# Issue order of the first- and second-layer matmuls on the tensor engine in the expert FFN's loop body and final trips

A Trainium2 kernel in raw Bass, reviewed for correctness before it was run.

## The reference

~~~python
import numpy as np
import jax
import jax.numpy as jnp
def _softmax(x, axis=-1):
    return jax.nn.softmax(x, axis=axis)
def _gelu(x):
    return jax.nn.gelu(x, approximate=True)
def _silu(x):
    return jax.nn.silu(x)
def _sigmoid(x):
    return jax.nn.sigmoid(x)
def _layernorm(x, axis=-1, eps=1e-05):
    m = jnp.mean(x, axis=axis, keepdims=True)
    v = jnp.var(x, axis=axis, keepdims=True)
    return (x - m) / jnp.sqrt(v + eps)
def _scatter_add(tgt, idx, src, axis=0):
    return tgt.at[idx].add(src)
def _segment_sum(src, seg, n):
    return jax.ops.segment_sum(src, seg, n)
kernel_name = 'mk_macaron_d1_jaxref_r8_023bc1'
def setup_inputs(seed: int=0):
    np.random.seed(seed)
    _w = jnp.asarray
    def _L0_attn_setup():
        import jax, jax.numpy as jnp
        import numpy as np
        KEY_DIM = 16
        key = jax.random.key(seed)
        k1, k2, k3, k4, k5 = jax.random.split(key, 5)
        B, N, D, H, KD, VD = (2, 256, 128, 16, 16, 64)
        return {'x': jax.random.normal(k1, (B, N, D), dtype=jnp.float32), 'query_proj': jax.random.normal(k2, (H, KD, D), dtype=jnp.float32) * 0.02, 'key_proj': jax.random.normal(k3, (H, KD, D), dtype=jnp.float32) * 0.02, 'value_proj': jax.random.normal(k4, (H, VD, D), dtype=jnp.float32) * 0.02, 'output_proj': jax.random.normal(k5, (D, H, VD), dtype=jnp.float32) * 0.02}
    _L0_attn_in = _L0_attn_setup()
    def _L0_ffn_setup():
        import jax, jax.numpy as jnp
        import numpy as np
        NS, L, H = (8, 256, 128)
        M, E, K = (512, 8, 2)
        EPS = 1e-09
        key = jax.random.key(seed)
        ks = jax.random.split(key, 5)
        s = 0.02
        return {'x': jax.random.normal(ks[0], (NS, L, H), jnp.float32), 'Wr': jax.random.normal(ks[1], (H, E), jnp.float32) * s, 'br': jnp.zeros((E,), jnp.float32), 'W1': jax.random.normal(ks[2], (E, H, M), jnp.float32) * s, 'b1': jnp.zeros((E, M), jnp.float32), 'W2': jax.random.normal(ks[3], (E, M, H), jnp.float32) * s, 'b2': jnp.zeros((E, H), jnp.float32)}
    _L0_ffn_in = _L0_ffn_setup()
    _d = {'L0_attn_x': _L0_attn_in['x'], 'L0_attn_query_proj': _L0_attn_in['query_proj'], 'L0_attn_key_proj': _L0_attn_in['key_proj'], 'L0_attn_value_proj': _L0_attn_in['value_proj'], 'L0_attn_output_proj': _L0_attn_in['output_proj'], 'L0_ffn_Wr': _L0_ffn_in['Wr'], 'L0_ffn_br': _L0_ffn_in['br'], 'L0_ffn_W1': _L0_ffn_in['W1'], 'L0_ffn_b1': _L0_ffn_in['b1'], 'L0_ffn_W2': _L0_ffn_in['W2'], 'L0_ffn_b2': _L0_ffn_in['b2']}
    _x0 = _d['L0_attn_x']
    _d['L0_attn_x'] = jax.random.normal(jax.random.fold_in(jax.random.key(seed), 1), (2, 1024, 128), dtype=_x0.dtype)
    del _x0
    return _d
def reference(L0_attn_x, L0_attn_query_proj, L0_attn_key_proj, L0_attn_value_proj, L0_attn_output_proj, L0_ffn_Wr, L0_ffn_br, L0_ffn_W1, L0_ffn_b1, L0_ffn_W2, L0_ffn_b2):
    def _L0_attn_ref(x, query_proj, key_proj, value_proj, output_proj):
        import jax, jax.numpy as jnp
        import numpy as np
        KEY_DIM = 16
        q = jnp.einsum('bnd,hkd->bnhk', x, query_proj)
        k = jnp.einsum('bnd,hkd->bnhk', x, key_proj)
        v = jnp.einsum('bnd,hvd->bnhv', x, value_proj)
        sim = jnp.einsum('bnkh,bmhk->bnhm', q, k)
        scale = jnp.asarray(1.0 / np.sqrt(KEY_DIM), dtype=sim.dtype)
        attn = jax.nn.softmax(sim * scale, axis=1)
        o = jnp.einsum('bnhm,bmhv->bnhv', attn, v)
        return jnp.einsum('bnhv,dhv->bnd', o, output_proj)
    def _L0_ffn_ref(x, Wr, br, W1, b1, W2, b2):
        import jax, jax.numpy as jnp
        import numpy as np
        NS, L, H = (8, 256, 128)
        M, E, K = (512, 8, 2)
        EPS = 1e-09
        ns, seq, h = x.shape
        flat = x.reshape(-1, h)
        logits = flat @ Wr + br
        probs = jax.nn.softmax(logits, axis=-1)
        vals, idx = jax.lax.top_k(probs, K)
        w = vals / (jnp.sum(vals, axis=-1, keepdims=True) + EPS)
        out_acc = jnp.zeros_like(flat)
        weight_acc = jnp.zeros((flat.shape[0],), flat.dtype)
        for e in range(E):
            we = jnp.sum(w * (idx == e), axis=-1)
            hmid = jax.nn.gelu(flat @ W1[e] + b1[e], approximate=False)
            y = hmid @ W2[e] + b2[e]
            out_acc = out_acc + we[:, None] * y
            weight_acc = weight_acc + we
        out = out_acc / (weight_acc[:, None] + EPS)
        return out.reshape(ns, seq, h)
    x = L0_attn_x
    x = x + 0.5 * _L0_ffn_ref(_layernorm(x, axis=-1), L0_ffn_Wr, L0_ffn_br, L0_ffn_W1, L0_ffn_b1, L0_ffn_W2, L0_ffn_b2)
    x = x + _L0_attn_ref(_layernorm(x, axis=-1), L0_attn_query_proj, L0_attn_key_proj, L0_attn_value_proj, L0_attn_output_proj)
    x = x + 0.5 * _L0_ffn_ref(_layernorm(x, axis=-1), L0_ffn_Wr, L0_ffn_br, L0_ffn_W1, L0_ffn_b1, L0_ffn_W2, L0_ffn_b2)
    return x
_drawn_inputs = setup_inputs
def setup_inputs(seed=0):
    import zlib
    import numpy as np
    out = dict(_drawn_inputs(seed))
    spreads = {'L0_ffn_br': (0.0, 0.1), 'L0_ffn_b1': (0.0, 0.469), 'L0_ffn_b2': (0.0, 0.1)}
    factors = {'L0_attn_query_proj': 8.0,
     'L0_attn_key_proj': 8.0,
     'L0_attn_value_proj': 8.0,
     'L0_attn_output_proj': 8.0}
    for name, (base, spread) in spreads.items():
        noise = np.random.default_rng([zlib.crc32(name.encode()), seed]).standard_normal(out[name].shape)
        drawn = base * np.exp(spread * noise) if base else spread * noise
        out[name] = jnp.asarray(drawn.astype(out[name].dtype))
    for name, factor in factors.items():
        out[name] = (out[name] * factor).astype(out[name].dtype)
    return out
~~~

## The kernel before

This version passed the check below.

Parts that the change does not touch are left out, as marked.

~~~python
import concourse.bass as bass
from concourse import mybir
from contextlib import ExitStack
F32 = mybir.dt.float32
F32R = mybir.dt.float32r
ALU = mybir.AluOpType
ACT = mybir.ActivationFunctionType
AX = mybir.AxisListType
P = 128
D = 128
B, N = 2, 1024
TOK = B * N
NT = TOK // P
GR = TOK // 512
TPG = NT // GR
E, M = 8, 512
MC = M // P
H, KD, VD = 16, 16, 64
MT = N // P
NP = H // 2
PAIRS = B * NP
STEPS = PAIRS * MT
ERING, VRING, SLOTS = 8, 4, 3
LEAD = 5
WARM = 5
LN_EPS = 1e-5
EPS = 1e-9
SCALE = float(KD) ** -0.5
C_ID, C_PRI = 0, P
C_W = P + E
def macaron_kernel(nc, x, cst, wqk, wv, wo, wr, br, w1, b1, w2, b2, out):
    ctx = ExitStack()
    with ctx:
        def sem(name):
            return ctx.enter_context(nc.semaphore(name))
        def sb(name, shape, dt, stack=ctx):
            return stack.enter_context(nc.sbuf_tensor(name, shape, dt))
        ps = ctx.enter_context(nc.psum_tensor("ps", [P, 8 * 512], F32))
        def bank(b, n=1):
            return ps[:, b * 512:(b + n) * 512]
        xt = sb("xt", [P, NT, D], F32)
        xhi = sb("xhi", [P, TOK], F32R)
        xlo = sb("xlo", [P, TOK], F32R)
        xn = sb("xn", [P, 2, TPG, D], F32)
        consts = sb("consts", [P, C_W], F32)
# ... lines 46 to 54 left out
        br_sb = sb("br_sb", [P, E], F32)
        b1_sb = sb("b1_sb", [P, 2, MC], F32)
        b2_sb = sb("b2_sb", [P, E], F32)
        w1raw = sb("w1raw", [P, 2, M], F32)
        w2raw = sb("w2raw", [P, 2, MC * D], F32)
        w1hi = sb("w1hi", [P, 2, M], F32R)
        w1lo = sb("w1lo", [P, 2, M], F32R)
        w2hi = sb("w2hi", [P, 2, MC * D], F32R)
        w2lo = sb("w2lo", [P, 2, MC * D], F32R)
        ffn = ExitStack()
        gb = sb("gb", [P, 2, TOK], F32, ffn)
# ... lines 66 to 74 left out
        col = sb("col", [P, 4, NT], F32, ffn)
        hhi = sb("hhi", [P, 2, MC, 512], F32R, ffn)
        xf = sb("xf", [P, TOK], F32, ffn)
        hlo = sb("hlo", [P, 2, MC, 512], F32R, ffn)
        ffn.close()
        att = ExitStack()
# ... lines 81 to 83 left out
        V = sb("V", [P, NT, H * VD], F32, att)
# ... lines 85 to 108 left out
        qkd = nc.dram_tensor("qk_parts", [2, H, KD, 2, TOK], F32, kind="Internal").ap()
        gd = [nc.dram_tensor(f"gates{f}", [P, P], F32, kind="Internal").ap() for f in range(2)]
# ... lines 111 to 115 left out
        s_w1hi = sem("s_w1hi")
        s_w1lo = sem("s_w1lo")
        s_fill = sem("s_fill")
        s_warm = sem("s_warm")
        s_out = sem("s_out")
        class Norm:
            def __init__(self, k, src):
# ... lines 123 to 132 left out
                self.hi = sem(f"n{k}_hi")
                self.lo = sem(f"n{k}_lo")
        norms = [Norm(0, None), Norm(1, acc), Norm(2, None), Norm(3, acc)]
        Y_BANKS = (4, 6, 7, 5)
# ... lines 137 to 140 left out
        def warm_pe():
            nc.tensor.matmul(bank(7), acc[:, 0:P], acc[:, 0:512], start=True, stop=True)
        def back_pe(pe, n, g):
            F = ffns[n.k // 2]
            pe.wait_ge(F.acc, A0 + GR * (E - 2) + g + 1)
            for t in range(TPG):
                at = (g * TPG + t) * P
                last = nc.tensor.transpose(bank(back_bank(n, g))[:, t * P:(t + 1) * P], n.src[:, at:at + P], ident)
            last.then_inc(n.back, 1)
        def finish_pe(pe, n, g):
            F = ffns[1]
            pe.wait_ge(F.acc, A0 + GR * (E - 3) + g + 1)
            for t in range(TPG):
                at = (g * TPG + t) * P
                nc.tensor.matmul(bank(back_bank(n, g))[:, t * P:(t + 1) * P], acc[:, at:at + P], ident, start=True, stop=False)
                if t == 0:
                    pe.wait_ge(F.scaled, S0 + GR * E)
                last = nc.tensor.matmul(bank(back_bank(n, g))[:, t * P:(t + 1) * P], ysc[:, (2 * GR - 1) % 2, t * P:(t + 1) * P],
                                        ident, start=False, stop=True)
            last.then_inc(n.back, 1)
        def residual_dve(dve, n, g):
# ... lines 162 to 165 left out
        def forward_pe(pe, n, g):
            pe.wait_ge(n.xn, g + 1)
            if g >= 2:
                pe.wait_ge(n.lo, g if n.k == 1 else g - 1)
            elif n.k == 1:
                pe.wait_ge(n.res, g + 1)
            for t in range(TPG):
                last = nc.tensor.transpose(bank(forward_bank(n, g))[:, t * P:(t + 1) * P], xn[:, g % 2, t, :], ident)
            last.then_inc(n.fwd, 1)
        def high_act(act, n, g):
            cols = slice(g * 512, (g + 1) * 512)
            act.wait_ge(n.fwd, g + 1)
            if n.k != 1:
                nc.scalar.activation(xf[:, cols], bank(forward_bank(n, g)), ACT.Copy).then_inc(n.x32, 1)
            nc.scalar.activation(xhi[:, cols], bank(forward_bank(n, g)), ACT.Copy).then_inc(n.hi, 1)
        def rstd_pool(pool, n, g):
            r = rstd[:, g * TPG:(g + 1) * TPG]
            pool.wait_ge(n.mv, g + 1)
            nc.gpsimd.tensor_scalar(r, mv[:, g * TPG:(g + 1) * TPG, 1], LN_EPS, None, ALU.add).then_inc(n.eps, 1)
            pool.wait_ge(n.eps, g + 1)
            nc.gpsimd.tensor_tensor(r, r, mhalf[:, :], ALU.pow).then_inc(n.rstd, 1)
        def statistics_dve(dve, n, g):
            if n.k == 0:
                dve.wait_ge(s_x[g], 16)
            else:
                dve.wait_ge(n.res, g + 1)
            for t in range(g * TPG, (g + 1) * TPG):
                last = nc.vector.bn_stats(stats[:, t, :], xt[:, t, :])
            last.then_inc(n.st, 1)
            dve.wait_ge(n.st, g + 1)
            for t in range(g * TPG, (g + 1) * TPG):
                last = nc.vector.bn_aggr(mv[:, t, :], stats[:, t, :])
            last.then_inc(n.mv, 1)
        def scaled_dve(dve, n, g):
            dve.wait_ge(n.rstd, g + 1)
            if g >= 2:
                dve.wait_ge(n.fwd, g - 1)
            for t in range(TPG):
                a = g * TPG + t
                last = nc.vector.tensor_scalar(xn[:, g % 2, t, :], xt[:, a, :], mv[:, a, 0:1], rstd[:, a:a + 1],
                                               ALU.subtract, ALU.mult)
            last.then_inc(n.xn, 1)
        def low_dve(dve, n, g):
            cols = slice(g * 512, (g + 1) * 512)
            dve.wait_ge(n.hi, g + 1)
            nc.vector.tensor_tensor(xlo[:, cols], bank(forward_bank(n, g)), xhi[:, cols].bitcast(F32),
                                    ALU.subtract).then_inc(n.lo, 1)
        class Ffn:
            def __init__(self, f, n, after):
                self.f, self.n, self.after = f, n, after
                self.logit = sem(f"f{f}_logit")
                self.sh = sem(f"f{f}_sh")
                self.ex = sem(f"f{f}_ex")
                self.lg = sem(f"f{f}_lg")
                self.chain = sem(f"f{f}_chain")
                self.g = sem(f"f{f}_g")
                self.gT = sem(f"f{f}_gT")
                self.gTs = sem(f"f{f}_gTs")
                self.gd = sem(f"f{f}_gd")
                self.whi = sem(f"f{f}_whi")
                self.wready = sem(f"f{f}_wready")
                self.h = sem(f"f{f}_h")
                self.gelu = sem(f"f{f}_gelu")
                self.hi = sem(f"f{f}_hi")
                self.lo = sem(f"f{f}_lo")
                self.y = sem(f"f{f}_y")
                self.scaled = sem(f"f{f}_scaled")
                self.gated = sem(f"f{f}_gated")
                self.acc = sem(f"f{f}_acc")
                self.w = [sem(f"f{f}_w{u}") for u in range(2)]
                self.gb = [sem(f"f{f}_gb{u}") for u in range(2)]
                self.b1 = [sem(f"f{f}_b1{u}") for u in range(2)]
        ffns = [Ffn(0, norms[0], norms[1]), Ffn(1, norms[2], norms[3])]
        Y0 = A0 = 2
        S0 = L0 = 4
        SKEW = 3
        ACT_HI = 2
        def load_expert(q, F, e, u):
            q.dma_start(w1raw[:, u, :], w1[bass.ds(e, 1), :, :].rearrange("a p n -> (a p) n")).then_inc(F.w[u], 16)
            q.dma_start(w2raw[:, u, :], w2[bass.ds(e, 1), :, :].rearrange("a p n -> (a p) n")).then_inc(F.w[u], 16)
        def load_gates(q, F, e, u):
            src = gd[F.f].rearrange("a b -> (a b)").rearrange("(e n) -> e n", e=E)[bass.ds(e, 1), :]
            q.dma_start(gb[:, u, :], src.broadcast_to([P, TOK])).then_inc(F.gb[u], 16)
        def load_bias(q, F, e, u):
            q.dma_start(b1_sb[:, u, :], b1[bass.ds(e, 1), :, :].rearrange("a p n -> (a p) n")).then_inc(F.b1[u], 16)
        def first_weights_sync(sp, F):
            for e in range(2):
                load_expert(sp, F, e, e)
                load_bias(sp, F, e, e)
        def first_weights_act(act, F):
            act.wait_ge(F.w[0], 32)
            high_weights(F, 0)
        def first_weights_pool(pool, F):
            pool.wait_ge(F.whi, 1)
            low_weights(F, 0)
        def first_high_act(act):
            act.wait_ge(ffns[0].w[0], 32)
            nc.scalar.activation(w1hi[:, 0, :], w1raw[:, 0, :], ACT.Copy).then_inc(s_w1hi, 1)
        def first_low_dve(dve):
            dve.wait_ge(s_w1hi, 1)
            nc.vector.tensor_tensor(w1lo[:, 0, :], w1raw[:, 0, :], w1hi[:, 0, :].bitcast(F32),
                                    ALU.subtract).then_inc(s_w1lo, 1)
        def second_high_act(act):
            nc.scalar.activation(w2hi[:, 0, :], w2raw[:, 0, :], ACT.Copy).then_inc(ffns[0].whi, 1)
        def second_low_pool(pool):
            pool.wait_ge(ffns[0].whi, 1)
            pool.wait_ge(s_w1lo, 1)
            nc.gpsimd.tensor_tensor(w2lo[:, 0, :], w2raw[:, 0, :], w2hi[:, 0, :].bitcast(F32),
                                    ALU.subtract).then_inc(ffns[0].wready, 1)
        def high_weights(F, u):
            nc.scalar.activation(w1hi[:, u, :], w1raw[:, u, :], ACT.Copy)
            nc.scalar.activation(w2hi[:, u, :], w2raw[:, u, :], ACT.Copy).then_inc(F.whi, 1)
        def low_weights(F, u):
            nc.gpsimd.tensor_tensor(w1lo[:, u, :], w1raw[:, u, :], w1hi[:, u, :].bitcast(F32), ALU.subtract)
            nc.gpsimd.tensor_tensor(w2lo[:, u, :], w2raw[:, u, :], w2hi[:, u, :].bitcast(F32),
                                    ALU.subtract).then_inc(F.wready, 1)
        def ffn_sync(sp, F):
            def weights(i):
                for u in range(2):
                    sp.wait_ge(F.wready, i * 2 + (u + 1))
                    load_expert(sp, F, i * 2 + (u + 2), u)
            weights(0)
            sp.wait_ge(F.gTs, 1)
            sp.dma_start(gd[F.f], gT[:, :]).then_inc(F.gd, 16)
            sp.wait_ge(F.gd, 16)
            for e in range(2):
                load_gates(sp, F, e, e)
            def refill(i):
                for u in range(2):
                    sp.wait_ge(F.gelu, i * 32 + 16 * (u + 1))
                    load_bias(sp, F, i * 2 + (u + 2), u)
                    if isinstance(i, int):
                        sp.wait_ge(F.gated, (GR + 1, 2 * GR)[u])
                    else:
                        sp.wait_ge(F.scaled, i * 8 + (S0 + 4 * (u + 1)))
                    load_gates(sp, F, i * 2 + (u + 2), u)
            refill(0)
            with sp.Fori(1, E // 2 - 1) as i:
                weights(i)
                refill(i)
        def ffn_units(eng, first, body, last):
            first()
            with eng.Fori(1, E // 2 - 1) as i:
                body(i)
            last(E // 2 - 1)
        def next_expert(i, s):
            return s % GR == 0 and not (isinstance(i, int) and i == E // 2 - 1 and s >= GR)
        def logits_pe(pe, F, g):
            pe.wait_ge(F.n.x32, g + 1)
            for t in range(g * TPG, (g + 1) * TPG):
                last = nc.tensor.matmul(bank(5)[:, t * E:(t + 1) * E], xf[:, t * P:(t + 1) * P], wr_sb[:, :],
                                        start=True, stop=True)
            last.then_inc(F.logit, 1)
        def ffn_pe(pe, F, outproj):
            n = F.n
            def hidden(i, s):
                u, tt = (s // GR) % 2, s % GR
                if F.f == 0 and isinstance(i, int) and i == 0 and s == 0:
                    pe.wait_ge(s_w1lo, 1)
                elif tt == 0:
                    pe.wait_ge(F.wready, i * 2 + (s // GR + 1))
                if isinstance(i, int) and i == 0 and s < GR:
                    pe.wait_ge(n.lo, tt + 1)
                for mc in range(MC):
                    if not (isinstance(i, int) and i == 0 and s == 0):
                        pe.wait_ge(F.lo, i * 32 + (4 * s + mc - 3 + L0))
                    w = slice(mc * P, (mc + 1) * P)
                    cols = slice(tt * 512, (tt + 1) * 512)
                    nc.tensor.matmul(bank(mc), w1lo[:, u, w], xhi[:, cols], start=True, stop=False)
                    nc.tensor.matmul(bank(mc), w1hi[:, u, w], xlo[:, cols], start=False, stop=False)
                    nc.tensor.matmul(bank(mc), w1hi[:, u, w], xhi[:, cols], start=False, stop=True).then_inc(F.h, 1)
            def output(i, s):
                u = s // GR
                pe.wait_ge(F.scaled, i * 8 + (s + S0 - 3))
                y = bank(Y_BANKS[s % 4])
                for mc in range(MC):
                    pe.wait_ge(F.lo, i * 32 + (4 * s + mc + 1 + L0))
                    w = slice(mc * D, (mc + 1) * D)
                    nc.tensor.matmul(y, w2lo[:, u, w], hhi[:, s % 2, mc, :], start=(mc == 0), stop=False)
                    nc.tensor.matmul(y, w2hi[:, u, w], hlo[:, s % 2, mc, :], start=False, stop=False)
                    last = nc.tensor.matmul(y, w2hi[:, u, w], hhi[:, s % 2, mc, :], start=False, stop=(mc == MC - 1))
                last.then_inc(F.y, 1)
            def first():
                if outproj:
                    outproj(0)
                    outproj(1)
                    forward_pe(pe, n, 0)
                    pe.wait_ge(n.res, 1)
                    outproj(2)
                    forward_pe(pe, n, 1)
                    pe.wait_ge(n.res, 2)
                    logits_pe(pe, F, 0)
                    logits_pe(pe, F, 1)
                    hidden(0, 0)
                    pe.wait_ge(n.res, 3)
                    outproj(3)
                    forward_pe(pe, n, 2)
                    hidden(0, 1)
                    pe.wait_ge(n.res, 4)
                else:
                    forward_pe(pe, n, 0)
                    warm_pe()
                    pe.wait_ge(s_cst, 48)
                    logits_pe(pe, F, 0)
                    forward_pe(pe, n, 1)
                    hidden(0, 0)
                    logits_pe(pe, F, 1)
                    hidden(0, 1)
                    forward_pe(pe, n, 2)
                    pe.wait_ge(F.wready, 1)
                output(0, 0)
                forward_pe(pe, n, 3)
                logits_pe(pe, F, 2)
                hidden(0, 2)
                logits_pe(pe, F, 3)
                output(0, 1)
                hidden(0, 3)
                output(0, 2)
                hidden(0, 4)
                pe.wait_ge(F.sh, 1)
                output(0, 3)
                hidden(0, 5)
                pe.wait_ge(F.g, 1)
                pe.wait_ge(F.scaled, S0 + 1)
                nc.tensor.transpose(bank(Y_BANKS[0])[:, 0:P], gte[:, :, :].rearrange("p e t -> p (e t)"),
                                    ident).then_inc(F.gT, 1)
                pe.wait_ge(F.gTs, 1)
                output(0, 4)
                for s in range(5, 2 * GR):
                    hidden(0, s + 1)
                    output(0, s)
            def body(i):
                for s in range(2 * GR):
                    hidden(i, s + 1)
                    output(i, s)
            def last(i):
                for s in range(2 * GR - 1):
                    hidden(i, s + 1)
                    if s >= 2 * GR - 3:
                        back_pe(pe, F.after, s - 2 * GR + 3)
                    output(i, s)
                if F.after.k == 1:
                    forward_pe(pe, F.after, 0)
                output(i, 2 * GR - 1)
            ffn_units(pe, first, body, last)
        def ffn_act(act, F):
            n = F.n
            def front(i, s):
                u = s // GR % 2
                if s % GR == 0:
                    act.wait_ge(F.b1[u], i * 16 + (s // (2 * GR) + 1) * 16)
                for mc in range(MC):
                    act.wait_ge(F.h, i * 32 + (4 * s + mc + 1))
                    if mc == ACT_HI:
                        act.wait_ge(F.y, i * 8 + (s + Y0 - 1))
                    if mc >= ACT_HI:
                        nc.scalar.activation(hhi[:, s % 2, mc, :], bank(mc), ACT.Gelu, bias=b1_sb[:, u, mc:mc + 1])
                    nc.scalar.activation(bank(mc), bank(mc), ACT.Gelu,
                                         bias=b1_sb[:, u, mc:mc + 1]).then_inc(F.gelu, 1)
            def back(i, s):
                if s % GR == 0:
                    u = (s // GR + 1) % 2
                    act.wait_ge(F.y, i * 8 + (s + Y0))
                    act.wait_ge(F.w[u], (i + (s // GR + 1) // 2) * 32 + 32)
                    high_weights(F, u)
            def first():
                high_act(act, n, 0)
                if F.f == 0:
                    second_high_act(act)
                high_act(act, n, 1)
                front(0, 0)
                high_act(act, n, 2)
                front(0, 1)
                back(0, 0)
                high_act(act, n, 3)
                front(0, 2)
                front(0, 3)
                act.wait_ge(F.sh, 1)
                nc.scalar.activation(ex[:, :, :], pr[:, :, :], ACT.Exp).then_inc(F.ex, 1)
                for s in range(3, 2 * GR):
                    front(0, s + 1)
                    back(0, s)
                    if s == 5 and F.f == 0:
                        att_weights_act(act)
            def body(i):
                for s in range(2 * GR):
                    front(i, s + 1)
                    back(i, s)
            def last(i):
                for s in range(2 * GR - 1):
                    front(i, s + 1)
                    if s == 0:
                        back(i, s)
            ffn_units(act, first, body, last)
        def ffn_pool(pool, F):
            def add(i, s):
                tt = s % GR
                pool.wait_ge(F.scaled, i * 8 + (s + 1 + S0))
                a = acc[:, tt * 512:(tt + 1) * 512]
                nc.gpsimd.tensor_tensor(a, a, ysc[:, s % 2, :], ALU.add).then_inc(F.acc, 1)
            def weights(i, s):
                if s % GR == GR - 2:
                    pool.wait_ge(F.whi, i * 2 + (s // GR + 3))
                    low_weights(F, s // GR)
            def gate_first(tt):
                if tt == 0:
                    pool.wait_ge(F.gb[0], 16)
                pool.wait_ge(F.scaled, S0 + tt + 1)
                a = acc[:, tt * 512:(tt + 1) * 512]
                nc.gpsimd.tensor_tensor(a, a, gb[:, 0, tt * 512:(tt + 1) * 512], ALU.mult).then_inc(F.gated, 1)
            def gate_second(s):
                tt = s % GR
                if tt == 0:
                    pool.wait_ge(F.gb[1], 16)
                pool.wait_ge(F.scaled, S0 + s + 1)
                y = ysc[:, s % 2, :]
                nc.gpsimd.tensor_tensor(y, y, gb[:, 1, tt * 512:(tt + 1) * 512], ALU.mult).then_inc(F.gated, 1)
            def first():
                pool.wait_ge(F.whi, 2)
                low_weights(F, 1)
                weights(0, 2)
                gate_first(0)
                pool.wait_ge(F.gated, 1)
                gate_second(4)
                pool.wait_ge(F.gated, 2)
                add(0, 4)
                for tt in range(1, GR):
                    gate_first(tt)
                for s in range(GR + 1, 2 * GR):
                    gate_second(s)
                    pool.wait_ge(F.gated, s + 1)
                    add(0, s)
                    weights(0, s)
                if F.f == 0:
                    att_weights_pool(pool)
            def body(i):
                for s in range(2 * GR):
                    add(i, s)
                    weights(i, s)
            def last(i):
                for s in range(2 * GR - F.f):
                    add(i, s)
                    if s == 5 and F.after.k == 1:
                        rstd_pool(pool, F.after, 0)
            ffn_units(pool, first, body, last)
        def marks_dve(dve, F):
            nc.vector.memset(mark[:, 0 + 4 * F.f:1 + 4 * F.f], 0.0).then_inc(F.scaled, S0)
            nc.vector.memset(mark[:, 1 + 4 * F.f:2 + 4 * F.f], 0.0).then_inc(F.acc, A0)
            nc.vector.memset(mark[:, 2 + 4 * F.f:3 + 4 * F.f], 0.0).then_inc(F.y, Y0)
            nc.vector.memset(mark[:, 3 + 4 * F.f:4 + 4 * F.f], 0.0).then_inc(F.lo, L0)
        def ffn_dve(dve, F):
            n = F.n
            def router():
                count = [0]
                def link(ins):
                    count[0] += 1
                    return ins.then_inc(F.chain, 1)
                def linked():
                    dve.wait_ge(F.chain, count[0])
                def over(t):
                    return t.unsqueeze(2).broadcast_to([P, NT, E])
                prio = priority.unsqueeze(1).broadcast_to([P, NT, E])
                dve.wait_ge(F.logit, GR)
                link(nc.vector.tensor_tensor(pr[:, :, :], bank(5)[:, 0:NT * E].rearrange("p (t e) -> p t e", e=E),
                                             br_sb[:, :].unsqueeze(1).broadcast_to([P, NT, E]), ALU.add))
                yield
                linked()
                link(nc.vector.tensor_reduce(col[:, 0, :], pr[:, :, :], AX.X, ALU.max))
                yield
                linked()
                nc.vector.tensor_tensor(pr[:, :, :], pr[:, :, :], over(col[:, 0, :]), ALU.subtract).then_inc(F.sh, 1)
                yield
                dve.wait_ge(F.sh, 1)
                link(nc.vector.scalar_tensor_tensor(gw[:, :, :], pr[:, :, :], 0.0, prio, ALU.is_equal, ALU.mult))
                for k in range(2):
                    one = pick[:, k, :, :]
                    yield
# ... lines 543 to 584 left out
            def chunks(i, s, part, gates=iter(()), links=0):
                for mc in part:
                    dve.wait_ge(F.gelu, i * 32 + (4 * s + mc + 1))
                    if mc < ACT_HI:
                        nc.vector.tensor_copy(hhi[:, s % 2, mc, :], bank(mc)).then_inc(F.hi, 1)
                        for _ in range(links):
                            next(gates, None)
                        dve.wait_ge(F.hi, i * 8 * ACT_HI + (ACT_HI * s + mc + 1))
                    nc.vector.tensor_tensor(hlo[:, s % 2, mc, :], bank(mc), hhi[:, s % 2, mc, :].bitcast(F32),
                                            ALU.subtract).then_inc(F.lo, 1)
                    for _ in range(links):
                        next(gates, None)
            def front(i, s, gates=iter(()), links=0):
                dve.wait_ge(F.y, i * 8 + (s + Y0 - 1))
                chunks(i, s, range(MC), gates, links)
            def back(i, s):
                u, tt = s // GR, s % GR
                dve.wait_ge(F.y, i * 8 + (s + 1 + Y0))
                if isinstance(i, int) and i == 0:
                    into = acc[:, tt * 512:(tt + 1) * 512] if s < GR else ysc[:, s % 2, :]
                    if s >= GR + 2:
                        dve.wait_ge(F.acc, s + A0 - 1 - GR)
                    nc.vector.tensor_scalar(into, bank(Y_BANKS[s % 4]), b2_sb[:, u:u + 1], None,
                                            ALU.add).then_inc(F.scaled, 1)
                    return
                if tt == 0:
                    dve.wait_ge(F.gb[u], i * 16 + 16)
                dve.wait_ge(F.acc, i * 8 + (s + A0 - 1 - GR))
                nc.vector.scalar_tensor_tensor(ysc[:, s % 2, :], bank(Y_BANKS[s % 4]), b2_sb[:, bass.ds(i * 2 + u, 1)],
                                               gb[:, u, tt * 512:(tt + 1) * 512], ALU.add,
                                               ALU.mult).then_inc(F.scaled, 1)
            def first():
                if n.k == 0:
# ... lines 618 to 661 left out
                dve.wait_ge(F.gT, 1)
                nc.vector.tensor_copy(gT[:, :], bank(Y_BANKS[0])[:, 0:P]).then_inc(F.gTs, 1)
                front(0, 5)
                back(0, 2)
# ... lines 666 to 724 left out
        VA, VALL = 16, 2 * NT
        UNITS = [(what, hg, g) for g in range(GR) for what in range(2) for hg in range(2)]
        PAIR_DMAS = 4
        FIRST = 12
        ST = 2 * 16
        HALF = len(UNITS) // B
        HEADS = 2 * STEPS
# ... lines 732 to 756 left out
        def att_sync(sp):
            def load_pair(k):
                b, p = divmod(k, NP)
                u = k % 2
                cols = slice(b * N, (b + 1) * N)
                queries = qkd[0, 2 * p:2 * p + 2, :, :, cols].rearrange("h k s n -> (h k s) n")
                for copy in range(2):
                    sp.dma_start(qs[copy:P:2, u, :].bitcast(F32), queries).then_inc(s_pair[u], 16)
                for part in range(2):
                    keys = qkd[1, 2 * p:2 * p + 2, :, part, cols].rearrange("h k n -> (h k) n")
                    sp.dma_start(ks[part:P:2, u, :].bitcast(F32),
                                 keys.unsqueeze(1).broadcast_to([2 * KD, 2, N])).then_inc(s_pair[u], 16)
            def stage(n):
                what, hg, g = UNITS[n]
                sp.wait_ge(s_qklo, n + 1)
                heads = slice(hg * 8, hg * 8 + 8)
                for part, st in enumerate((sthi, stlo)):
                    dst = qkd[what, heads, :, part, g * 512:(g + 1) * 512].rearrange("h k n -> (h k) n")
# ... lines 775 to 790 left out
        def att_pe(pe):
# ... lines 792 to 794 left out
            def queries(u):
                what, hg, g = UNITS[u]
                pe.wait_ge(n.lo, g + 1)
                if u == 1:
                    pe.wait_ge(ffns[0].scaled, S0 + GR * E)
                if u >= 2:
                    pe.wait_ge(s_qklo, u - 1)
                cols = slice(g * 512, (g + 1) * 512)
                w = slice((what * 2 + hg) * P, (what * 2 + hg + 1) * P)
                o = bank(4 + u % 2)
                nc.tensor.matmul(o, wqklo[:, w], xhi[:, cols], start=True, stop=False)
                nc.tensor.matmul(o, wqkhi[:, w], xlo[:, cols], start=False, stop=False)
                nc.tensor.matmul(o, wqkhi[:, w], xhi[:, cols], start=False, stop=True).then_inc(s_qk, 1)
            def values(unit):
                t, half = divmod(unit, 2)
                if unit == 0:
                    pe.wait_ge(ffns[0].scaled, S0 + GR * E)
                if unit == 2:
                    pe.wait_ge(n.res, 2)
                if half == 0 and t % TPG == 0:
                    pe.wait_ge(n.lo, t // TPG + 1)
                if 3 <= unit < VA:
                    pe.wait_ge(s_va, unit - 2)
                elif VA <= unit < VA + 2:
                    pe.wait_ge(s_va, unit - 1)
                elif unit >= VA + 2 and unit % 2 == 0:
                    pe.wait_ge(s_va, VA + (unit - VA) // 2)
                elif unit >= VA + 2:
                    pe.wait_ge(s_vd, (unit - VA - 1) // 2)
                w = slice(half * 512, (half + 1) * 512)
                cols = slice(t * P, (t + 1) * P)
                o = bank(value_bank(unit))
                nc.tensor.matmul(o, xlo[:, cols], wvhi[:, w], start=True, stop=False)
                nc.tensor.matmul(o, xhi[:, cols], wvlo[:, w], start=False, stop=False)
                nc.tensor.matmul(o, xhi[:, cols], wvhi[:, w], start=False, stop=True).then_inc(s_v, 1)
            def scores(heads):
                heads = [u for u in heads if u < HEADS]
                for half in range(2):
                    for u in heads:
                        t, x = divmod(u, 2)
                        k, m = divmod(t, MT)
                        if half == 0 and m == 0 and x == 0:
                            pe.wait_ge(s_pair[k % 2], 16 * PAIR_DMAS * (k // 2 + 1))
                        if half == 0 and u >= SLOTS:
                            pe.wait_ge(s_max, u - SLOTS + 1)
                        rows = slice(x * 64, (x + 1) * 64)
                        last = nc.tensor.matmul(bank(slot_bank(u) + half), ks[rows, k % 2, m * P:(m + 1) * P],
                                                qs[rows, k % 2, half * 512:(half + 1) * 512], start=True, stop=True)
                        if half == 1:
                            last.then_inc(s_s, 1)
            def products(t, half):
                k, m = divmod(t, MT)
                pe.wait_ge(s_exp, 2 * t + 2)
                pe.wait_ge(s_vs, t + 1)
                if m == 0 and k > 0:
                    pe.wait_ge(s_o[half], k)
                for x in range(2):
                    last = nc.tensor.matmul(bank(6 + half)[x * VD:(x + 1) * VD, :], vs[:, t % VRING, x * VD:(x + 1) * VD],
                                            ef[:, (2 * t + x) % ERING, half * 512:(half + 1) * 512],
                                            start=(m == 0), stop=(m == MT - 1))
                last.then_inc(s_av[half], 1)
            def outproj(b, j, o):
                for p in range(NP):
                    last = nc.tensor.matmul(o, oT[b][:, p, j * P:(j + 1) * P], wo_sb[:, p, :],
                                            start=(p == 0), stop=(p == NP - 1))
                return last
# ... lines 861 to 887 left out
            def outproj_group(g):
# ... lines 889 to 892 left out
                if g == 2:
                    pe.wait_ge(s_o[0], PAIRS)
                    pe.wait_ge(s_o[1], PAIRS)
                for tt in range(TPG):
                    last = outproj(b, j + tt, bank(back_bank(norms[2], g))[:, tt * D:(tt + 1) * D])
                last.then_inc(norms[2].back, 1)
            return outproj_group
# ... lines 900 to 945 left out
        def att_dve(dve):
# ... lines 947 to 998 left out
            for u in range(2, HEADS):
                maxima(u)
                if u % 2 == 1 and u >= 5:
                    inverses((u - 3) // 2)
                for k in range(PAIRS - 1):
# ... lines 1004 to 1073 left out
        def _(dve):
# ... lines 1075 to 1079 left out
            ffn_dve(dve, ffns[1])
        @block.tensor
        def _(pe):
            pe.wait_ge(s_warm, 1)
# ... lines 1084 to 1091 left out
def kernel(L0_attn_x, L0_attn_query_proj, L0_attn_key_proj, L0_attn_value_proj, L0_attn_output_proj,
# ... lines 1093 to 1101 left out
    arrays = {
# ... lines 1103 to 1109 left out
        "w1": L0_ffn_W1,
        "b1": np.asarray(L0_ffn_b1).reshape(E, MC, P).transpose(0, 2, 1),
        "w2": np.asarray(L0_ffn_W2).reshape(E, MC, P, D).transpose(0, 2, 1, 3).reshape(E, P, MC * D),
        "b2": np.asarray(L0_ffn_b2).T,
    }
    nc = bacc.Bacc("TRN2", target_bir_lowering=False, num_devices=1)
    feed, args = {}, []
    for name, a in arrays.items():
        a = np.ascontiguousarray(a)
        feed[f"in_{name}"] = a
        args.append(nc.dram_tensor(f"in_{name}", a.shape, F32, kind="ExternalInput").ap())
    args.append(nc.dram_tensor("out_0", (B, N, D), F32, kind="ExternalOutput").ap())
# ... lines 1122 to 1124 left out
~~~

## The change

Each FFN step has four first-layer chunks into banks 0-3 and four second-layer chunks accumulated into one Y bank. Before, the tensor engine issued all four first-layer chunks of step s+1 and then all four second-layer chunks of step s. The new `both(i, s)` alternates them chunk by chunk, because `hidden_chunk(i, s + 1, mc)` and `output_chunk(i, s, mc)` become ready on the same `F.lo` count. Second-layer work then fills the time the tensor engine would spend waiting for the next chunk, while the prologue and the last two paired steps keep the old order.

~~~diff
--- before.py
+++ after.py
@@ -317,35 +317,45 @@
                                         start=True, stop=True)
             last.then_inc(F.logit, 1)
         def ffn_pe(pe, F, outproj):
             n = F.n
+            def hidden_chunk(i, s, mc):
+                u, tt = (s // GR) % 2, s % GR
+                if F.f == 0 and isinstance(i, int) and i == 0 and s == 0 and mc == 0:
+                    pe.wait_ge(s_w1lo, 1)
+                elif tt == 0 and mc == 0:
+                    pe.wait_ge(F.wready, i * 2 + (s // GR + 1))
+                if isinstance(i, int) and i == 0 and s < GR and mc == 0:
+                    pe.wait_ge(n.lo, tt + 1)
+                if not (isinstance(i, int) and i == 0 and s == 0):
+                    pe.wait_ge(F.lo, i * 32 + (4 * s + mc - 3 + L0))
+                w = slice(mc * P, (mc + 1) * P)
+                cols = slice(tt * 512, (tt + 1) * 512)
+                nc.tensor.matmul(bank(mc), w1lo[:, u, w], xhi[:, cols], start=True, stop=False)
+                nc.tensor.matmul(bank(mc), w1hi[:, u, w], xlo[:, cols], start=False, stop=False)
+                nc.tensor.matmul(bank(mc), w1hi[:, u, w], xhi[:, cols], start=False, stop=True).then_inc(F.h, 1)
+            def output_chunk(i, s, mc):
+                u = s // GR
+                if mc == 0:
+                    pe.wait_ge(F.scaled, i * 8 + (s + S0 - 3))
+                pe.wait_ge(F.lo, i * 32 + (4 * s + mc + 1 + L0))
+                y = bank(Y_BANKS[s % 4])
+                w = slice(mc * D, (mc + 1) * D)
+                nc.tensor.matmul(y, w2lo[:, u, w], hhi[:, s % 2, mc, :], start=(mc == 0), stop=False)
+                nc.tensor.matmul(y, w2hi[:, u, w], hlo[:, s % 2, mc, :], start=False, stop=False)
+                last = nc.tensor.matmul(y, w2hi[:, u, w], hhi[:, s % 2, mc, :], start=False, stop=(mc == MC - 1))
+                if mc == MC - 1:
+                    last.then_inc(F.y, 1)
             def hidden(i, s):
-                u, tt = (s // GR) % 2, s % GR
-                if F.f == 0 and isinstance(i, int) and i == 0 and s == 0:
-                    pe.wait_ge(s_w1lo, 1)
-                elif tt == 0:
-                    pe.wait_ge(F.wready, i * 2 + (s // GR + 1))
-                if isinstance(i, int) and i == 0 and s < GR:
-                    pe.wait_ge(n.lo, tt + 1)
                 for mc in range(MC):
-                    if not (isinstance(i, int) and i == 0 and s == 0):
-                        pe.wait_ge(F.lo, i * 32 + (4 * s + mc - 3 + L0))
-                    w = slice(mc * P, (mc + 1) * P)
-                    cols = slice(tt * 512, (tt + 1) * 512)
-                    nc.tensor.matmul(bank(mc), w1lo[:, u, w], xhi[:, cols], start=True, stop=False)
-                    nc.tensor.matmul(bank(mc), w1hi[:, u, w], xlo[:, cols], start=False, stop=False)
-                    nc.tensor.matmul(bank(mc), w1hi[:, u, w], xhi[:, cols], start=False, stop=True).then_inc(F.h, 1)
+                    hidden_chunk(i, s, mc)
             def output(i, s):
-                u = s // GR
-                pe.wait_ge(F.scaled, i * 8 + (s + S0 - 3))
-                y = bank(Y_BANKS[s % 4])
                 for mc in range(MC):
-                    pe.wait_ge(F.lo, i * 32 + (4 * s + mc + 1 + L0))
-                    w = slice(mc * D, (mc + 1) * D)
-                    nc.tensor.matmul(y, w2lo[:, u, w], hhi[:, s % 2, mc, :], start=(mc == 0), stop=False)
-                    nc.tensor.matmul(y, w2hi[:, u, w], hlo[:, s % 2, mc, :], start=False, stop=False)
-                    last = nc.tensor.matmul(y, w2hi[:, u, w], hhi[:, s % 2, mc, :], start=False, stop=(mc == MC - 1))
-                last.then_inc(F.y, 1)
+                    output_chunk(i, s, mc)
+            def both(i, s):
+                for mc in range(MC):
+                    hidden_chunk(i, s + 1, mc)
+                    output_chunk(i, s, mc)
             def first():
                 if outproj:
                     outproj(0)
                     outproj(1)
@@ -395,12 +405,13 @@
                     hidden(0, s + 1)
                     output(0, s)
             def body(i):
                 for s in range(2 * GR):
-                    hidden(i, s + 1)
-                    output(i, s)
+                    both(i, s)
             def last(i):
-                for s in range(2 * GR - 1):
+                for s in range(2 * GR - 3):
+                    both(i, s)
+                for s in range(2 * GR - 3, 2 * GR - 1):
                     hidden(i, s + 1)
                     if s >= 2 * GR - 3:
                         back_pe(pe, F.after, s - 2 * GR + 3)
                     output(i, s)
~~~

## The check

The check is the build for the chip, then a run in the instruction-level simulator with its race detector on. The run must end, and the outputs must be finite and agree with the reference within bounds. The ways it can end:

A. it passes
B. a data race: two accesses to the same memory (SBUF, PSUM or DRAM) that nothing orders, a PSUM bank conflict among them
C. a semaphore race: a wait that different increments can meet, or an increment or clear that is not ordered with a wait and can change what the wait sees
D. deadlock or hang: instructions wait on each other for ever, whether the build finds the cycle, the simulator stops, or the run times out
E. NaN or inf turns up in an output or on the way
F. wrong values: finite, but they differ from the reference by more than the check allows
G. a read of memory that was never written or still holds another tile's data, or an access out of bounds
H. the build refuses the kernel: no space, an operand or instruction that the hardware rules do not allow, or a check of the builder such as low-precision accumulation
I. the chip stops the program with an error

## The review, before the run

**Waits of the two chunks.** `hidden_chunk(i, s+1, mc)` waits for `i*32 + 4(s+1) + mc - 3 + 4`, which is `i*32 + 4s + mc + 5`. `output_chunk(i, s, mc)` waits for `i*32 + 4s + mc + 1 + 4`, the same number. DVE reaches it when the subtraction of chunk (s, mc) has finished. At that point bank `mc` is free, and `hhi` and `hlo` of that chunk are complete.

**What output lost by moving earlier.** `output_chunk(s, 0)` used to run after PE had seen `lo(s, 3)`; now it has seen only `lo(s, 0)`.
- It reads only chunk `mc` of `hhi` and `hlo`. For mc 0-1 DVE writes `hhi`. For mc 2-3 ACT writes it before the gelu increment, which DVE awaits before `lo`.
- Its weights were covered by the `F.wready` wait of that expert's first hidden chunk, several steps earlier.
- Its Y bank is covered by `F.scaled >= i*8 + s + S0 - 3`, which means back(s-4) is done. That wait sits at mc 0, before the `start=True` matmul.

**What other engines infer from PE.** `F.y` for step s still fires after all of hidden(s+1) and output(s). `F.h` for (s+1, mc) still implies output(s-1), and now some of output(s) too. No ordering is weakened.
- DVE front(s+2) waits for `s + 2 + Y0 - 1`, so output(s) has finished with `hhi[s%2]`. ACT's wait at `mc == ACT_HI` is the same count.
- ACT `back` rewrites weight half u only after `F.y >= i*8 + s + Y0`. At s=4 this means output(3) is complete, so hidden(0..3) is complete as well.

**Deadlock, the least trusted place.** The one new dependence is that hidden(s+1, 1..3) now sits behind output(s, 0), and so behind scaled(s-4).
- A cycle would need back(s-4) to depend on hidden(s+1), meaning DVE issues front(s+1) before back(s-4), a lag of five.
- The visible DVE order is `front(0, 5)` then `back(0, 2)`, and `SKEW = 3`. Back(s-4) therefore precedes front(s), whose `lo` PE already awaits. The middle of the DVE loop is not shown, so this rests on the visible lag.
- Back(s-4) also needs Pool add(s-6). Pool can stall there on `whi` from an ACT step well before hidden(s+1), and on `F.scaled` from back(s-6), which DVE issues before back(s-4).
- The `F.wready` wait keeps its position at mc 0, after output(s-1). Pool's weights(i, 2) supplies 2i+3 for hidden(i, 8), and weights(i-1, 6) supplies 2i+2 for hidden(i, 4).

**Trip counts.** The body emits hidden 1..8 and output 0..7 for i = 1, 2. `last` emits both(0..4), giving hidden 1..5 and output 0..4. The pairs s = 5, 6 follow with `back_pe` groups 0 and 1 between hidden and output as before, then output 7. Each hidden chunk increments `F.h` once, and each output increments `F.y` once at `mc == MC - 1`. Totals are unchanged.

**PSUM accumulation.** The Y group stays open while hidden chunks use `start=True`. Hidden uses banks 0-3 and Y uses 4, 6, 7, 5. The Trainium skill's PSUM page limits the clearing to the 2 KiB bank of the output, so partial Y sums survive. Attention already holds banks 6 and 7 open across score matmuls in other banks.

**Special cases.** With `F.f == 0`, i = 0, s = 0, chunk 0 waits on `s_w1lo` and later chunks skip both branches. The `n.lo` wait is kept at mc 0. For a register `i`, the `isinstance` tests still short-circuit. `last` inside `output_chunk` is a local name, so the outer function is not disturbed.

**Numerics.** The matmul order within each bank is unchanged, so the sums are identical. No shape, dtype or allocation changes, and the loop body holds the same instruction count.

Chances: A 92%, B 2%, C 1%, D 3%, E 0.3%, F 0.7%, G 0.3%, H 0.5%, I 0.2%.
Forecast: A.

## The result

The version passed the check. It also gave the right result on a Trainium2 chip.

## Which parts matter

Each of these was run through the same check:

- the change without its part at lines 399 to 402 (from `hidden(i, s + 1)`) of the kernel before: passed the check

## Why

**What the runs decide.** The whole change passed and gave the right result on the chip. The version without its part at lines 399 to 402 also passed. That version keeps the old `body` and `last`, so `both` is never called and only the chunk helpers are new. The two passes cover the helpers alone and the helpers with the new order.

**Operands of an early output chunk.** `output_chunk(i, s, 0)` now issues before PE has seen `lo(s, 3)`. It reads only chunk `mc` of `hhi` and `hlo`, and `pe.wait_ge(F.lo, i * 32 + (4 * s + mc + 1 + L0))` counts DVE's subtraction for exactly that chunk. The paired `hidden_chunk(i, s + 1, mc)` waits for `4(s+1) + mc - 3 + 4`, which is the same number. Inside `both` the hidden chunk issued just before has already waited for that count, so the output's own `F.lo` wait adds nothing there. It is needed in the final `output(i, 2 * GR - 1)` of `last`, where no hidden step has waited for these counts: with a single wait there for chunk 0's count, chunks 1 to 3 could read `hhi` and `hlo` before they were written (not run).

**The completion count of a step.** Splitting the loop moved the increment into a helper called four times. `if mc == MC - 1:` keeps it at one `F.y` per step. Without that guard `F.y` would run four times too fast. DVE's wait `i * 8 + (s + Y0 - 1)` and ACT's wait at `ACT_HI` could then release `hhi` and `hlo` while PE still read them (not run).

**The Y bank.** `start=True` falls on `mc == 0`, behind `pe.wait_ge(F.scaled, i * 8 + (s + S0 - 3))`. With the mark of 4, that count means back(s-4) has read the bank, and `Y_BANKS[s % 4]` returns to it every four steps. The accumulation now stays open while hidden chunks start groups of their own, but those use `bank(mc)`, banks 0 to 3, against 4, 6, 7 and 5. The Trainium skill, page "PSUM — Partial Sum Buffer", says a starting matmul clears written-bits only within its own 2 KiB bank. A Y sum sharing a bank with a hidden chunk would have lost its partial value (not run).

**Deadlock.** In PE's order, `output_chunk(i, s, 0)` stands before `hidden_chunk(i, s + 1, 1)`, so the `scaled` wait now holds back hidden chunks 1 to 3 of step s+1.
- DVE's visible order is `front(0, 5)`, then `back(0, 2)`, a lag of three. At that lag back(s-4) stands before front(s), whose `lo` count PE awaits in any case.
- Back(s-4) waits for Pool's add(s-6).
- Pool's weight work after add(w) waits for ACT's back(w+2), which follows front(w+3). The latest w that can stand in front of add(s-6) is s-7, so it needs at most hidden(s-4), five steps before hidden(s+1).

A DVE lag of five would have closed a cycle (not run).

**Weight halves.** At s = 4, ACT rewrites half 0 after `F.y >= i*8 + 4 + Y0`, which is output(3). In the new order PE has by then finished hidden(0) to hidden(4), so no matmul that uses the old contents of half 0 remains.

**Trip counts.** `body` gives hidden 1 to 8 and output 0 to 7. `last` gives five pairs by `both`, two in the old order with `back_pe`, then output 7. The split `range(2 * GR - 3)` and `range(2 * GR - 3, 2 * GR - 1)` neither repeats nor skips a step.

**Not settled.** The middle of the DVE loop is left out, so its lag there is inferred from the printed lines and the pass. No timing is shown, so whether the order gains speed is unknown. Interleaving in the prologue or in the last two pairs was not run.

## On a chip

The check counts a PSUM bank conflict among the data races. On the chip, engines that nothing orders may meet on one PSUM bank and quadrant at once, which the Trainium skill's PSUM page says the hardware reports as an error without arbitrating. Here Y and hidden chunks use different banks, the printed semaphore waits order PE's writes to a bank against ACT's and DVE's accesses to it, and the chip result shown was right. No number of chip runs is given.

## The review in hindsight

The review forecast A and was right. Two steps decided it. One showed that both chunk kinds wait on "the same number" of `F.lo`, so an output chunk issued early still has its operands. The other placed back(s-4) before front(s) in DVE's order, so the moved `scaled` wait adds no cycle.

One remark is loose: the weights are said to be covered by a wait "several steps earlier". For the first step of an expert, s = 4 for example, that wait stands at hidden(4, 0), paired with output(3), only one step before output(4). The ordering still holds, because PE passes the wait before it issues output(4, 0).

The remark that Pool can stall on an ACT step "well before hidden(s+1)" was not counted out. Counting gives hidden(s-4) at the latest for that ACT step, which confirms that it comes well before hidden(s+1).

## What to carry to other kernels

When two loops on one engine are interleaved, write out each chunk's wait as a number and check that it covers all the bytes that chunk reads or overwrites, since the old order may have given more than the wait did. Check that an increment moved into a helper still fires once per step, and that every wait now standing in front of other work cannot depend on that work through the other engines' program order. For an accumulation left open across other starting matmuls on trn2, check that those matmuls write other PSUM banks, or other 32-partition quadrants of the same bank.
